# A change to a kernel

A Trainium2 kernel in raw Bass. Each change is traced through the code before it is run; then its result is given, and at the end why.

## The inputs

From the reference program:

~~~python
kernel_name = 'mk_seq_postln_d2_jaxref_r8_1ddf5a'
~~~

The reference program's inputs, by name, type and shape:

~~~text
L0_attn_x: float32 [2, 512, 512]
L0_attn_Wqk_w: float32 [128, 512]
L0_attn_Wqk_b: float32 [128]
L0_attn_Wv_w: float32 [64, 512]
L0_attn_Wv_b: float32 [64]
L0_attn_Wo_w: float32 [512, 64]
L0_attn_Wo_b: float32 [512]
L0_ffn_w1: float32 [1792, 512]
L0_ffn_w1_scale: float32 [14, 4]
L0_ffn_w3: float32 [1792, 512]
L0_ffn_w3_scale: float32 [14, 4]
L0_ffn_w2: float32 [512, 1792]
L0_ffn_w2_scale: float32 [4, 14]
L1_attn_wq: float32 [512, 512]
L1_attn_bq: float32 [512]
L1_attn_wk: float32 [512, 512]
L1_attn_bk: float32 [512]
L1_attn_wv: float32 [512, 512]
L1_attn_bv: float32 [512]
L1_attn_wl: float32 [512, 512]
L1_attn_bl: float32 [512]
L1_ffn_gate_w: float32 [1376, 512]
L1_ffn_up_w: float32 [1376, 512]
L1_ffn_down_w: float32 [512, 1376]
L1_ffn_gate_scale: float32 []
L1_ffn_up_scale: float32 []
L1_ffn_down_scale: float32 []
~~~

## The kernel

This version passes the check below. Parts that the changes do not touch are left out, as marked.

~~~python
from contextlib import ExitStack
import concourse.bass as bass
from concourse import mybir
P = 128
B, N, D = 2, 512, 512
T = B * N
TILES = T // P
TB = N // P
KC = D // P
H0, E0 = 8, 8
HD0 = H0 * E0
H1, E1 = 32, 16
J0 = 1792 // P
J1 = (1376 + P - 1) // P
EARLY = 4
LATE = 5
STACK_ON_VECTOR = 1
OT_ON_VECTOR = (2, 3, 4, 5)
EPS = 1e-5
PARTS = 3
ROWS = PARTS * PARTS * E0
STACK = 96
RAW = 2
RING = 8
UNITS = 3 * J0 + 3 * KC + 3 * J1
U_DOWN0, U_QKV1, U_GU1, U_DOWN1 = 2 * J0, 3 * J0, 3 * J0 + 3 * KC, 3 * J0 + 3 * KC + 2 * J1
ALU = mybir.AluOpType
ACT = mybir.ActivationFunctionType
F32, F32R, BF16, I32 = mybir.dt.float32, mybir.dt.float32r, mybir.dt.bfloat16, mybir.dt.int32
AX = mybir.AxisListType
def ring_index(u):
    return u if u < U_QKV1 else u - 3 * KC
def gate_up_order(chunks):
    early = [(j, b) for b in range(B) for j in range(EARLY)]
    return early + [(j, b) for j in range(EARLY, chunks) for b in range(B)]
GU0, GU1 = gate_up_order(J0), gate_up_order(J1)
def build(nc, xT, x, wqkv, bqkv, wo, eye, eye16, units, unit_scale, b1, ffn1_scale, out):
    with ExitStack() as ctx:
        def sb(name, shape, dt=F32, at=ctx):
            return at.enter_context(nc.sbuf_tensor(name, shape, dt))
        def sem(name):
            return ctx.enter_context(nc.semaphore(name))
        banks = [ctx.enter_context(nc.psum_tensor(f"banks{i}", [P, 2, 512], F32)) for i in range(4)]
# ... lines 44 to 49 left out
        ident = sb("ident", [P, P])
        ident16 = sb("ident16", [P, P], BF16)
        uscale = sb("uscale", [P, 3 * J0, KC])
        fscale = sb("fscale", [P, 3])
        z = sb("z", [P, 2, D])
        sg = sb("sg", [P, 2, N])
# ... lines 56 to 62 left out
        QT = [None, None]
        KT = [None, None]
        Qst = [None, None]
        V0 = [None, None]
        QT[0] = sb("QT0", [P, H0, N], BF16, s0)
        KT[0] = sb("KT0", [P, H0, N], BF16, s0)
        Qst[0] = sb("Qst0", [P, TB, H0, STACK], BF16, s0)
        Kst = sb("Kst", [P, TB, H0, STACK], BF16, s0)
        V0[0] = sb("V00", [P, TB, H0, 32], F32, s0)
        QT[1] = sb("QT1", [P, H0, N], BF16, s0)
        KT[1] = sb("KT1", [P, H0, N], BF16, s0)
        Qst[1] = sb("Qst1", [P, TB, H0, STACK], BF16, s0)
        V0[1] = sb("V01", [P, TB, H0, 32], F32, s0)
        w_qkv = sb("w_qkv", [P, KC, 192], F32, s0)
        b_qkv = sb("b_qkv", [P, 192], F32, s0)
        w_o = sb("w_o", [P, D], F32, s0)
        qkv = sb("qkv", [P, TB, 192], F32, s0)
        smax = sb("smax", [P, TB, H0], F32, s0)
        srest = sb("srest", [P, TB, H0], F32, s0)
        OT = sb("OT", [P, 4, 256], F32, s0)
        o_rec = sb("o_rec", [P, 2, TB, 4], F32, s0)
        o_norm = sb("o_norm", [P, TB, P], F32, s0)
        oT = sb("oT", [P, N], F32, s0)
        with ExitStack() as s0x:
            xT0 = sb("xT0", [P, KC, T], F32, s0x)
            part = sb("part", [P, PARTS, 2, TB, HD0], BF16, s0x)
            rest = sb("rest", [P, 2, TB, HD0], F32, s0x)
        PT = [sb(f"PT{i}", [P, 4, TB, 256], F32, s0) for i in range(2)]
        s0.close()
        with ExitStack() as s1:
            hid0 = sb("hid0", [P, J0, 2, T], F32R, s1)
        with ExitStack() as s2:
            w_qkv1 = sb("w_qkv1", [P, 3, KC, 2, D], F32R, s2)
            bias1 = sb("bias1", [P, 3, D], F32, s2)
            qpad = sb("qpad", [P, H1, 32], F32, s2)
            kpad = sb("kpad", [P, H1, 32], F32, s2)
            qT = sb("qT", [P, 32, H1], F32, s2)
            kT = sb("kT", [P, 32, H1], F32, s2)
            kbd = sb("kbd", [P, 32, 4, H1], F32, s2)
            vs = sb("vs", [P, E1, H1], F32, s2)
            vT = sb("vT", [P, 2, 32, E1], F32, s2)
            vbd = sb("vbd", [P, 32, 4, E1 + 1], F32, s2)
            mx1 = sb("mx1", [P, 32], F32, s2)
            pr = sb("pr", [P, 32, 32], F32, s2)
            prT = sb("prT", [P, 32, 32], F32, s2)
            rec1 = sb("rec1", [P, 32], F32, s2)
            cn = sb("cn", [P, E1, 32], F32, s2)
            ctx1 = sb("ctx1", [P, H1, E1], F32, s2)
        with ExitStack() as s3:
            hid1 = sb("hid1", [P, J1, 2, T], F32R, s3)
        got = {n: sem("got_" + n) for n in
               ("wqkv", "bqkv", "xT0", "xT1", "eye", "x", "wo", "uscale", "fscale", "bias1")}
        raw_in = [sem(f"raw_in{i}") for i in range(RAW)]
        w_ready = sem("w_ready")
        pool_init = sem("pool_init")
        dve_stack, act_stack = sem("dve_stack"), sem("act_stack")
        pool_v = sem("pool_v")
        pool_parts = sem("pool_parts")
        pool_pads = sem("pool_pads")
        pool_step = sem("pool_step")
        pool_rstd, pool_ve = sem("pool_rstd"), sem("pool_ve")
        pe_qkv0 = sem("pe_qkv0")
        pe_T = sem("pe_T")
        pe_S = sem("pe_S")
        pe_W = sem("pe_W")
        pe_ST = sem("pe_ST")
        pe_PV = sem("pe_PV")
        pe_OT = sem("pe_OT")
        pe_oT = sem("pe_oT")
        pe_y = sem("pe_y")
        pe_xT = sem("pe_xT")
        pe_G = sem("pe_G")
        pe_U = sem("pe_U")
# ... lines 136 to 164 left out
        def unit_used(r):
            layer = r >= U_QKV1
            k = r - layer * U_QKV1
            chunks, order, base = (J0, J1)[layer], (GU0, GU1)[layer], layer * len(GU0)
            if k < 2 * chunks:
                return (pe_G, pe_U)[k % 2], base + order.index((k // 2, B - 1)) + 1
            if k - 2 * chunks < chunks - LATE:
                return pe_down, layer * (J0 - LATE) + k - 2 * chunks + 1
            return pe_y, (2 + layer) * TILES
        def stack_read(n):
            if n == STACK_ON_VECTOR:
                return dve_T, 1
            return act_T, n + 1 - (n > STACK_ON_VECTOR)
        def output_read(u):
            if u in OT_ON_VECTOR:
                return dve_OT, OT_ON_VECTOR.index(u) + 1
            return act_OT, u + 1 - sum(v < u for v in OT_ON_VECTOR)
        def place(rows, a, qk):
            v = rows.rearrange("p t h (i j e) -> p (t h) i j e", i=PARTS, j=PARTS)
            return v[:, :, :, a, :] if qk else v[:, :, a, :, :]
        def spread(a, qk):
            src = part[:, a, qk].rearrange("p t (h e) -> p (t h) e", e=E0)
            return src.unsqueeze(2).to_broadcast([P, TB * H0, PARTS, E0])
        def bank0(t):
            return t % 2 if t < TB else t
        def gate_up_banks(layer, k):
            return (2, 3) if layer == 0 or k % 2 else (0, 1)
        def bank16(i):
            return bank[i].bitcast(BF16)
        block = ctx.enter_context(nc.Block())
        @block.sync
        def _(sp):
            sp.dma_start(w_qkv[:], wqkv).then_inc(got["wqkv"], 16)
            sp.dma_start(xT0[:, :, 0:N], xT[0]).then_inc(got["xT0"], 16)
            sp.dma_start(b_qkv[:], bqkv.partition_broadcast(P)).then_inc(got["bqkv"], 16)
            sp.dma_start(xT0[:, :, N:], xT[1]).then_inc(got["xT1"], 16)
            sp.dma_start(ident[:], eye).then_inc(got["eye"], 16)
            sp.dma_start(ident16[:], eye16).then_inc(got["eye"], 16)
            sp.dma_start(uscale[:], unit_scale.partition_broadcast(P)).then_inc(got["uscale"], 16)
            sp.dma_start(w_o[:], wo).then_inc(got["wo"], 16)
            sp.dma_start(x_tok[:], x.rearrange("(t p) d -> p t d", p=P)).then_inc(got["x"], 16)
            sp.dma_start(fscale[:], ffn1_scale.partition_broadcast(P)).then_inc(got["fscale"], 16)
            for u in range(UNITS):
                if u >= RAW:
                    sp.wait_ge(w_ready, u - RAW + 1)
                sp.dma_start(raw[:, u % RAW, :], units[u]).then_inc(raw_in[u % RAW], 16)
                if u == U_QKV1 + 3 * KC - 1:
                    sp.wait_ge(pe_y, 2 * TILES)
                    sp.dma_start(bias1[:], b1.partition_broadcast(P)).then_inc(got["bias1"], 16)
            for t in range(TILES):
                sp.wait_ge(dve_xn, 3 * TILES + t + 1)
                sp.dma_start(out[t * P:(t + 1) * P, :], x_tok[:, t, :]).then_inc(out_done, 16)
            sp.wait_ge(out_done, 16 * TILES)
        @block.gpsimd
        def _(pool):
            ms = nc.gpsimd.memset
            steps = [0]
            def step(ins):
                steps[0] += 1
                ins.then_inc(pool_step, 1)
                pool.wait_ge(pool_step, steps[0])
            def inverse_deviation(n):
                pool.wait_ge(dve_var, n + 1)
                if n >= 2:
                    pool.wait_ge(dve_xn, n - 1)
                nc.gpsimd.tensor_tensor(rstd[:, n % 2:n % 2 + 1], mv[:, n % 2, 1:2], half[:], ALU.pow)\
                    .then_inc(pool_rstd, 1)
            ms(ones[:], 1.0)
            ms(half[:], -0.5)
            ms(Kst[:, :, :, ROWS:ROWS + 3], 1.0)
            ms(Kst[:, :, :, ROWS + 3:STACK], 0.0)
            for b in range(B):
                ms(Qst[b][:, :, :, ROWS:STACK], 0.0)
                ms(V0[b][:, :, :, E0:E0 + 1], 1.0)
                ms(V0[b][:, :, :, E0 + 1:], 0.0)
            ms(o_norm[:, :, HD0:HD0 + 1], 1.0)
            step(ms(o_norm[:, :, HD0 + 1:], 0.0))
            for a in (QT[0], KT[0], QT[1]):
                step(ms(a[STACK:P, :, :].bitcast(F32), 0.0))
            ms(KT[1][STACK:P, :, :].bitcast(F32), 0.0).then_inc(pool_init, 1)
            pool.wait_ge(pool_init, 1)
            for b in range(B):
                pool.wait_ge(dve_qkv0, TB * (b + 1))
                nc.gpsimd.tensor_copy(V0[b][:, :, :, 0:E0],
                                      qkv[:, :, 2 * HD0:].rearrange("p t (h e) -> p t h e", e=E0)).then_inc(pool_v, 1)
            pool.wait_ge(dve_stack, 1)
            pool.wait_ge(act_stack, 1)
            qk = qkv[:, :, 0:2 * HD0].rearrange("p t (q x) -> p q t x", q=2)
            step(nc.gpsimd.tensor_copy(part[:, 0], qk))
# ... lines 254 to 256 left out
            nc.gpsimd.tensor_copy(part[:, 2], rest[:]).then_inc(pool_parts, 1)
            pool.wait_ge(got["uscale"], 16)
            for u in range(UNITS):
                if u == RING:
# ... lines 261 to 264 left out
                if u == U_GU1:
# ... lines 266 to 275 left out
                    pool.wait_ge(pool_pads, 2)
                    pool.wait_ge(got["bias1"], 16)
                if U_GU1 <= u < U_GU1 + TILES:
                    s = u - U_GU1
                    pool.wait_ge(act_ve, s + 1)
                    v = vs[:].rearrange("p e h -> p h e")
                    nc.gpsimd.tensor_tensor(v, v, bias1[:, 2, :].rearrange("p (h e) -> p h e", e=E1),
                                            ALU.add).then_inc(pool_ve, 1)
                    if s >= 2:
# ... lines 285 to 289 left out
                if U_QKV1 <= u < U_GU1:
                    k = u - U_QKV1
                    dst = w_qkv1[:, k // KC, k % KC]
                    if k % 2 == 0:
                        pool.wait_ge(pe_down, k // 2 + 1)
                else:
                    r = ring_index(u)
                    dst = ring[:, r % RING]
                    if r >= RING:
                        pool.wait_ge(*unit_used(r - RING))
                pool.wait_ge(raw_in[u % RAW], 16 * (u // RAW + 1))
                scale = uscale[:, u, :] if u < U_QKV1 else ones[:]
                by = scale.unsqueeze(2).to_broadcast([P, KC, P])
                w, hi, lo = (a.rearrange("p (c m) -> p c m", c=KC) for a in (w, dst[:, 0, :], dst[:, 1, :]))
                ins = nc.gpsimd.tensor_tensor(hi, w, by, ALU.mult)
                if u < U_QKV1:
                    ins = nc.gpsimd.tensor_tensor(w, w, by, ALU.mult)
                step(ins)
                nc.gpsimd.tensor_tensor(lo, w, hi.bitcast(F32), ALU.subtract).then_inc(w_ready, 1)
            for n in range(3 * TILES, 4 * TILES):
                inverse_deviation(n)
        @block.tensor
        def _(pe):
            def split_product(psum, sh, sl, mh, ml, first, last):
                nc.tensor.matmul(psum, sh, mh, start=first, stop=False)
                nc.tensor.matmul(psum, sh, ml, start=False, stop=False)
                return nc.tensor.matmul(psum, sl, mh, start=False, stop=last)
            def project0(t):
                if t == 0:
                    pe.wait_ge(got["wqkv"], 16)
                if t % TB == 0:
                    pe.wait_ge(got[f"xT{t // TB}"], 16)
                if t >= 2:
                    pe.wait_ge(dve_qkv0, t - 1)
                for c in range(KC):
                    mm = nc.tensor.matmul(bank[t % 2][:, 0:192], xT0[:, c, t * P:(t + 1) * P], w_qkv[:, c, :],
                                          start=(c == 0), stop=(c == KC - 1))
                mm.then_inc(pe_qkv0, 1)
            def transpose_stack(b, fills):
                if b == 0:
                    pe.wait_ge(got["eye"], 32)
                for i in fills:
                    n = 8 * b + i
                    if i < 2:
                        pe.wait_ge(dve_stack if n == 0 else act_stack, b + 1)
                    if n >= 6:
                        pe.wait_ge(*stack_read(n - 6))
                    src = (Kst, Qst[b])[i % 2]
                    for hh in range(2):
                        for t in range(TB):
                            c = hh * N + t * P
                            mm = nc.tensor.transpose(bank16(2 + n % 6)[0:STACK, c:c + P],
                                                     src[:, t, 2 * (i // 2) + hh, :], ident16[:])
                    mm.then_inc(pe_T, 1)
            def scores_for_max(b, tiles):
                for i in tiles:
                    h, t = divmod(i, TB)
                    n = b * H0 * TB + i
                    if n == 0:
                        pe.wait_ge(pool_init, 1)
                    if i % (2 * TB) == 0:
                        pe.wait_ge(*stack_read(8 * b + h))
                        pe.wait_ge(*stack_read(8 * b + h + 1))
                    if n >= 2:
                        pe.wait_ge(dve_max, n - 1)
                    nc.tensor.matmul(bank[n % 2], QT[b][:, h, t * P:(t + 1) * P], KT[b][:, h, :],
                                     start=True, stop=True).then_inc(pe_S, 1)
            def transpose_max(b, i):
                pe.wait_ge(dve_mparts, b + 1)
                if b == 0:
                    pe.wait_ge(*stack_read(11))
                if i >= 2:
                    pe.wait_ge((act_W, dve_W)[b], i - 1)
                for hh in range(2):
                    for t in range(TB):
                        c = hh * N + t * P
                        mm = nc.tensor.transpose(bank16((6, 0)[b] + i % 2)[64:STACK, c:c + P],
                                                 Qst[b][:, t, 2 * i + hh, 64:STACK], ident16[:])
                mm.then_inc(pe_W, 1)
            def scores_transposed(u, i):
                b, g, half = u // 4, u // 2 % 2, u % 2
                n = 4 * u + i
                if n % 2 == 0 and half == 0:
                    pe.wait_ge((act_W, dve_W)[b], (4 * g + i) // 2 + 1)
                if n >= 2:
                    pe.wait_ge(act_exp, n - 1)
                for kt in range(TB):
                    mm = nc.tensor.matmul(
                        banks[1 + n % 2][:, kt // 2, (kt % 2) * 256:(kt % 2) * 256 + 256],
                        KT[b][:, 4 * g + i, kt * P:(kt + 1) * P],
                        QT[b][:, 4 * g + i, half * 256:(half + 1) * 256], start=True, stop=True)
                mm.then_inc(pe_ST, 1)
            def weigh_values(u, kt):
                b, g = u // 4, u // 2 % 2
# ... lines 384 to 388 left out
                for i in range(4):
                    mm = nc.tensor.matmul(bank[6 + u % 2][32 * i:32 * i + 32, 0:256],
                                          V0[b][:, kt, 4 * g + i, :], PT[u % 2][:, i, kt, :],
                                          start=(kt == 0), stop=(kt == TB - 1), skip_group_check=True)
                if kt == TB - 1:
                    mm.then_inc(pe_PV, 1)
            def output_to_tokens(b):
                if b == 0:
                    pe.wait_ge(dve_W, 4)
                else:
                    pe.wait_ge(act_exp, 32)
                for u in range(4 * b, 4 * b + 4):
                    pe.wait_ge(*output_read(u))
                for g in range(2):
                    for t in range(TB):
                        mm = nc.tensor.transpose(bank[(0, 4)[b] + g][:, t * P:(t + 1) * P],
                                                 OT[:, 2 * g + t // 2, (t % 2) * P:(t % 2) * P + P], ident[:])
                    mm.then_inc(pe_OT, 1)
            def output_to_features(b):
                pe.wait_ge(dve_on, 2 * b + 2)
                pe.wait_ge(pool_init, 1)
                for t in range(TB):
                    mm = nc.tensor.transpose(bank[(0, 4)[b]][:, t * P:(t + 1) * P], o_norm[:, t, :], ident[:])
                mm.then_inc(pe_oT, 1)
            def output_product(t):
                if t % TB == 0:
                    pe.wait_ge(act_oT, t // TB + 1)
                if t == 0:
                    pe.wait_ge(got["wo"], 16)
                if t in (2, 3):
                    pe.wait_ge(dve_xl, t - 1)
                c = (t % TB) * P
                nc.tensor.matmul(bank[bank0(t)], oT[:, c:c + P], w_o[:], start=True, stop=True).then_inc(pe_y, 1)
            def transpose_x(layer, t, to):
                n = layer * TILES + t
                pe.wait_ge(dve_xn, n + 1)
                if layer == 2 and t > 0:
                    pe.wait_ge(*((dve_xl, n) if t < 5 else (dve_sub, TILES) if t < 7 else (dve_cn, TILES)))
                for c in range(KC):
                    mm = nc.tensor.transpose(bank[to][:, c * P:(c + 1) * P], x_tok[:, t, c * P:(c + 1) * P], ident[:])
                mm.then_inc(pe_xT, 1)
            def gate_up(layer, k):
                j, b = (GU0, GU1)[layer][k]
                kk = k + layer * len(GU0)
                u = (0, U_GU1)[layer] + 2 * j
                if j == 0:
                    ready = (0, 2 * TILES)[layer] + TB * (b + 1)
                    pe.wait_ge(dve_xl, ready)
                if k == 0 and layer == 0:
                    pe.wait_ge(act_exp, 4 * 8)
                if k == 0 and layer == 1:
                    pe.wait_ge(dve_ke, TILES)
                if k == 1 and layer == 1:
                    pe.wait_ge(act_ve, TILES)
                    pe.wait_ge(dve_xl, 2 * TILES + 5)
                g, up = gate_up_banks(layer, k)
                for what, psum, done, free in ((0, bank[g], pe_G, act_silu), (1, bank[up], pe_U, dve_h)):
                    pe.wait_ge(w_ready, u + what + 1)
                    if layer == 0 and k >= 1:
                        pe.wait_ge(free, kk)
                    if layer == 1 and k >= 2:
                        pe.wait_ge(free, kk - 1)
                    w = ring[:, ring_index(u + what) % RING].rearrange("p s (c m) -> p s c m", c=KC)
                    cols = slice(b * N, (b + 1) * N)
                    for c in range(KC):
                        mm = split_product(psum, w[:, 0, c, :], w[:, 1, c, :], xh[:, c, cols], xl[:, c, cols],
                                           c == 0, c == KC - 1)
                    mm.then_inc(done, 1)
            def down_chunk(layer, j, t):
                chunks = (J0, J1)[layer]
                hid = (hid0, hid1)[layer]
                w = ring[:, ring_index((U_DOWN0, U_DOWN1)[layer] + j) % RING]
                cols = slice(t * P, (t + 1) * P)
                return split_product(bank[t], hid[:, j, 0, cols], hid[:, j, 1, cols], w[:, 0, :], w[:, 1, :],
                                     j == 0, j == chunks - 1)
            def down(layer, between):
                chunks = (J0, J1)[layer]
                base = layer * len(GU0)
                order = ([6, 7, 0, 1, 4, 5, 2, 3], [4, 5, 6, 7, 0, 1, 2, 3])[layer]
                for j in range(chunks - LATE):
                    pe.wait_ge(w_ready, (U_DOWN0, U_DOWN1)[layer] + j + 1)
                    pe.wait_ge(dve_hl, base + max(k for k, x in enumerate((GU0, GU1)[layer]) if x[0] == j) + 1)
                    for t in order:
                        if layer == 1 and j == 0 and t == 0:
                            pe.wait_ge(act_silu, base + 2 * chunks - 1)
                        if layer == 1 and j == 0 and t == 1:
                            pe.wait_ge(dve_h, base + 2 * chunks - 1)
                        if j == 0 and t == order[-2]:
                            pe.wait_ge(act_silu, base + 2 * chunks)
                        if j == 0 and t == order[-1]:
                            pe.wait_ge(dve_h, base + 2 * chunks)
                        mm = down_chunk(layer, j, t)
                    mm.then_inc(pe_down, 1)
                pe.wait_ge(dve_hl, base + 2 * chunks)
                pe.wait_ge(w_ready, (U_DOWN0, U_DOWN1)[layer] + chunks)
                for t in range(TILES):
                    for j in range(chunks - LATE, chunks):
                        mm = down_chunk(layer, j, t)
                    mm.then_inc(pe_y, 1)
                    between(t)
            def project1(t):
                cols = slice(t * P, (t + 1) * P)
                if t == 0:
                    pe.wait_ge(w_ready, U_GU1)
# ... lines 493 to 495 left out
                for i, (done, free) in enumerate(((pe_q1, dve_qe), (pe_k1, dve_ke), (pe_v1, act_ve))):
                    if t:
                        pe.wait_ge(free, t)
                    for c in range(KC):
                        sh, sl = xh[:, c, cols], xl[:, c, cols]
                        mm = split_product(bank[i], sh, sl, w_qkv1[:, i, c, 0, :], w_qkv1[:, i, c, 1, :],
                                           c == 0, c == KC - 1)
                    mm.then_inc(done, 1)
            def scores1(t):
                pe.wait_ge(dve_qT, t + 1)
                pe.wait_ge(act_kbd, t + 1)
                if t == 0:
                    pe.wait_ge(dve_xl, TILES + 6)
                if t:
                    pe.wait_ge(dve_sub, t)
                for s in range(8):
                    for j in range(4):
                        i = 4 * s + j
                        mm = nc.tensor.matmul(bank[4 + s // 4][32 * j:32 * j + 32, (s % 4) * P:(s % 4 + 1) * P],
                                              qT[:, i, :], kbd[:, i, :, :], start=True, stop=True,
                                              skip_group_check=True)
                mm.then_inc(pe_S1, 1)
            def context1(t):
                pe.wait_ge(dve_prT, t + 1)
                pe.wait_ge(act_vbd, t + 1)
                if t == 0:
                    pe.wait_ge(dve_xl, 2 * TILES)
                    pe.wait_ge(pool_pads, 2)
                if t:
                    pe.wait_ge(dve_cn, t)
                W = 4 * (E1 + 1)
                for s in range(8):
                    for g in range(4):
                        mm = nc.tensor.matmul(bank[6 + s // 4][32 * g:32 * g + 32, (s % 4) * W:(s % 4 + 1) * W],
                                              prT[:, 4 * s + g, :], vbd[:, 4 * s + g, :, :], start=True, stop=True,
                                              skip_group_check=True)
                mm.then_inc(pe_C1, 1)
            for t in range(TILES):
                project0(t)
            transpose_stack(0, range(8))
            for h in range(H0):
                scores_for_max(0, range(4 * h, 4 * h + 4))
                if 3 <= h < 7:
                    transpose_stack(1, range(2 * h - 6, 2 * h - 4))
            scores_for_max(1, range(4))
            for i in range(4):
                transpose_max(0, i)
                scores_for_max(1, range(4 + 2 * i, 6 + 2 * i))
            for u in range(4):
                for i in range(4):
                    scores_transposed(u, i)
                    n = 12 + 2 * (4 * u + i)
                    scores_for_max(1, range(n, min(n + 2, 32)))
                    if u:
                        weigh_values(u - 1, i)
                    if u == 3:
                        transpose_max(1, i)
            for u in range(4, 8):
                for i in range(4):
                    scores_transposed(u, i)
                    weigh_values(u - 1, i)
                    if (u, i) == (5, 0):
                        output_to_tokens(0)
                    if (u, i) == (5, 2):
                        output_to_features(0)
# ... lines 561 to 575 left out
            for t in range(TB, TILES):
                output_product(t)
            gate_up(0, 0)
            gate_up(0, 1)
            transpose_x(0, 4, 4)
            transpose_x(0, 5, 5)
            gate_up(0, 2)
            transpose_x(0, 6, 6)
            transpose_x(0, 7, 7)
            for k in range(3, len(GU0)):
                gate_up(0, k)
            def after_down0(t):
                if t >= 3 and t % 2 == 1:
                    transpose_x(1, t - 3, t - 3)
                    transpose_x(1, t - 2, t - 2)
            down(0, after_down0)
            for s in range(TILES):
                project1(s)
                if s == 0:
                    transpose_x(1, 6, 6)
                    transpose_x(1, 7, 7)
                if s >= 1:
                    scores1(s - 1)
                if s >= 3:
                    transpose_x(2, s - 3, 3)
                if s >= 2:
                    context1(s - 2)
            gate_up(1, 0)
            scores1(7)
            context1(6)
            gate_up(1, 1)
            context1(7)
            transpose_x(2, 5, 4)
            gate_up(1, 2)
            transpose_x(2, 6, 5)
            transpose_x(2, 7, 6)
            for k in range(3, len(GU1)):
                gate_up(1, k)
            down(1, lambda t: None)
        @block.scalar
        def _(act):
            def stack_q(b):
                act.wait_ge(*((dve_parts, 1), (pool_parts, 1))[b])
                if b == 0:
                    act.wait_ge(pool_init, 1)
                for a in range(PARTS):
                    ins = nc.scalar.copy(place(Qst[b][:, :, :, 0:ROWS], a, 0), spread(a, 0))
                ins.then_inc(act_stack, 1)
            def stack_k1():
                act.wait_ge(pool_parts, 1)
                act.wait_ge(pe_T, 7)
                for a in range(PARTS):
                    nc.scalar.copy(place(Kst[:, :, :, 0:ROWS], a, 1), spread(a, 1))
            def evacuate_stack(n):
                act.wait_ge(pe_T, n + 1)
                b, i = divmod(n, 8)
                h = i // 2 * 2
                dst = (KT, QT)[i % 2][b][0:STACK, h:h + 2, :]
                nc.scalar.copy(dst, bank16(2 + n % 6)[0:STACK, :].rearrange("p (h n) -> p h n", h=2)).then_inc(act_T, 1)
            def evacuate_max0(i):
                act.wait_ge(pe_W, i + 1)
                nc.scalar.copy(QT[0][64:STACK, 2 * i:2 * i + 2, :],
                               bank16(6 + i % 2)[64:STACK, :].rearrange("p (h n) -> p h n", h=2))\
                    .then_inc(act_W, 1)
            def exponential(u, i):
                if u >= 2 and i == 0:
                    act.wait_ge(pe_PV, u - 1)
                n = 4 * u + i
                act.wait_ge(pe_ST, n + 1)
                nc.scalar.activation(PT[u % 2][:, i].rearrange("p k n -> p (k n)"),
                                     banks[1 + n % 2][:].rearrange("p k n -> p (k n)"), ACT.Exp).then_inc(act_exp, 1)
            def evacuate_output(u):
                act.wait_ge(pe_PV, u + 1)
                if u >= 4:
                    act.wait_ge(pe_OT, 2)
                nc.scalar.copy(OT[:, u % 4, :], bank[6 + u % 2][:, 0:256]).then_inc(act_OT, 1)
            def evacuate_oT(b):
                act.wait_ge(pe_oT, b + 1)
                nc.scalar.copy(oT[:], bank[(0, 4)[b]]).then_inc(act_oT, 1)
            def x_hi(n, bk):
                act.wait_ge(pe_xT, n + 1)
                t = n % TILES
                nc.scalar.copy(xh[:, :, t * P:(t + 1) * P],
                               bank[bk].rearrange("p (c n) -> p c n", c=KC)).then_inc(act_xh, 1)
            def hidden(layer, k):
                kk = k + layer * len(GU0)
                j, b = (GU0, GU1)[layer][k]
                act.wait_ge(pe_G, kk + 1)
                if kk >= 2:
                    act.wait_ge(dve_h, kk - 1)
                if layer and k == 0:
                    act.wait_ge(got["fscale"], 16)
                nc.scalar.activation(sg[:, kk % 2, :], bank[gate_up_banks(layer, k)[0]], ACT.Silu,
                                     scale=fscale[:, 0:1] if layer else 1.0).then_inc(act_silu, 1)
                act.wait_ge(dve_h, kk + 1)
                nc.scalar.copy((hid0, hid1)[layer][:, j, 0, b * N:(b + 1) * N], hf[:, kk % 2, :]).then_inc(act_hh, 1)
            stack_q(0)
            for n in range(8):
                if n != STACK_ON_VECTOR:
                    evacuate_stack(n)
            stack_k1()
            stack_q(1)
            for n in range(8, 16):
                evacuate_stack(n)
            for i in range(4):
                evacuate_max0(i)
            for u in range(4):
                for i in range(4):
                    exponential(u, i)
                if 1 <= u < 3:
                    evacuate_output(u - 1)
            for u in range(4, 8):
                for i in range(4):
                    exponential(u, i)
                    if (u, i) == (5, 2):
                        evacuate_oT(0)
                    if (u, i) == (7, 0):
                        x_hi(0, 0)
# ... lines 694 to 705 left out
            x_hi(7, 7)
            for k in range(3, len(GU0)):
                hidden(0, k)
            for t in range(TILES):
                x_hi(TILES + t, t)
            def k_blocks(t):
                act.wait_ge(dve_kT, t + 1)
                if t == 0:
                    act.wait_ge(pool_pads, 2)
                else:
                    act.wait_ge(pe_S1, t)
                for g in range(4):
                    rows = slice(32 * g, 32 * g + 32)
                    ins = nc.scalar.copy(kbd[rows, :, g, :], kT[rows])
                ins.then_inc(act_kbd, 1)
            def v_blocks(t):
                act.wait_ge(dve_vT, t + 1)
                if t == 0:
                    act.wait_ge(pool_pads, 2)
                else:
                    act.wait_ge(pe_C1, t)
                for j in range(4):
                    to = vbd[32 * j:32 * j + 32].rearrange("p (s g) i e -> p s g i e", g=4)
                    for g in range(4):
                        ins = nc.scalar.copy(to[:, :, g, j, 0:E1],
                                             vT[32 * g:32 * g + 32, t % 2].rearrange("p (s i) e -> p s i e", i=4)[:, :, j, :])
                ins.then_inc(act_vbd, 1)
            def evacuate_v(t):
                act.wait_ge(pe_v1, t + 1)
                if t == 0:
                    act.wait_ge(pe_y, 2 * TILES)
                else:
                    act.wait_ge(dve_vT, t)
                nc.scalar.copy(vs[:].rearrange("p e h -> p h e"),
                               bank[2].rearrange("p (h e) -> p h e", e=E1)).then_inc(act_ve, 1)
            def exp1(t):
                act.wait_ge(dve_sub, t + 1)
                nc.scalar.activation(pr[:], pr[:], ACT.Exp, scale=E1 ** -0.5).then_inc(act_E1, 1)
            for s in range(TILES):
# ... lines 745 to 759 left out
            x_hi(2 * TILES + 7, 6)
            for k in range(3, len(GU1)):
                hidden(1, k)
        @block.vector
        def _(dve):
            tt, ts = nc.vector.tensor_tensor, nc.vector.tensor_scalar
            steps = [0]
            def step(ins):
                steps[0] += 1
                ins.then_inc(dve_step, 1)
                dve.wait_ge(dve_step, steps[0])
            def evacuate_qkv(t):
                if t == 0:
                    dve.wait_ge(got["bqkv"], 16)
                if t == TB:
                    dve.wait_ge(pool_v, 1)
                dve.wait_ge(pe_qkv0, t + 1)
                tt(qkv[:, t % TB, :], bank[t % 2][:, 0:192], b_qkv[:], ALU.add).then_inc(dve_qkv0, 1)
            def split_qk0():
                dve.wait_ge(dve_qkv0, TB)
                qk = qkv[:, :, 0:2 * HD0].rearrange("p t (q x) -> p q t x", q=2)
                step(nc.vector.tensor_copy(part[:, 0], qk))
                step(tt(rest[:], qk, part[:, 0], ALU.subtract))
                step(nc.vector.tensor_copy(part[:, 1], rest[:]))
                step(tt(rest[:], rest[:], part[:, 1], ALU.subtract))
                nc.vector.tensor_copy(part[:, 2], rest[:]).then_inc(dve_parts, 1)
            def stack_k0():
                dve.wait_ge(dve_parts, 1)
                dve.wait_ge(pool_init, 1)
                for a in range(PARTS):
                    ins = nc.vector.tensor_copy(place(Kst[:, :, :, 0:ROWS], a, 1), spread(a, 1))
                ins.then_inc(dve_stack, 1)
            def evacuate_stack0():
                dve.wait_ge(pe_T, STACK_ON_VECTOR + 1)
                nc.vector.tensor_copy(QT[0][0:STACK, 0:2, :],
                                      bank16(2 + STACK_ON_VECTOR)[0:STACK, :].rearrange("p (h n) -> p h n", h=2))\
                    .then_inc(dve_T, 1)
            def maxima(b, h):
                if b == 1 and h == 0:
                    dve.wait_ge(dve_mparts, 1)
                for t in range(TB):
                    n = (b * H0 + h) * TB + t
                    dve.wait_ge(pe_S, n + 1)
                    nc.vector.tensor_reduce(smax[:, t, h:h + 1], bank[n % 2], AX.X, ALU.max,
                                            negate=True).then_inc(dve_max, 1)
            def split_max(b):
                dve.wait_ge(dve_max, 32 * (b + 1))
                if b:
                    dve.wait_ge(dve_mparts, 1)
                if b == 0:
                    dve.wait_ge(pool_init, 1)
                to = [Qst[b][:, :, :, ROWS + a] for a in range(PARTS)]
                step(nc.vector.tensor_copy(to[0], smax[:]))
                step(tt(srest[:], smax[:], to[0], ALU.subtract))
                step(nc.vector.tensor_copy(to[1], srest[:]))
                step(tt(srest[:], srest[:], to[1], ALU.subtract))
                nc.vector.tensor_copy(to[2], srest[:]).then_inc(dve_mparts, 1)
            def evacuate_max1(i):
                dve.wait_ge(pe_W, 4 + i + 1)
                nc.vector.tensor_copy(QT[1][64:STACK, 2 * i:2 * i + 2, :],
                                      bank16(i % 2)[64:STACK, :].rearrange("p (h n) -> p h n", h=2))\
                    .then_inc(dve_W, 1)
            def evacuate_output(u):
                dve.wait_ge(pe_PV, u + 1)
                if u >= 4:
                    dve.wait_ge(pe_OT, 2)
                nc.vector.tensor_copy(OT[:, u % 4, :], bank[6 + u % 2][:, 0:256]).then_inc(dve_OT, 1)
            def normalise_output(b):
                if b == 0:
                    dve.wait_ge(pool_init, 1)
                else:
                    dve.wait_ge(dve_on, 2)
                    dve.wait_ge(pe_oT, 1)
# ... lines 833 to 841 left out
            def x_lo(n, bk):
                dve.wait_ge(act_xh, n + 1)
                t = n % TILES
                tt(xl[:, :, t * P:(t + 1) * P], bank[bk].rearrange("p (c n) -> p c n", c=KC),
                   xh[:, :, t * P:(t + 1) * P].bitcast(F32), ALU.subtract).then_inc(dve_xl, 1)
            def add_residual(n, src):
                layer, t = divmod(n, TILES)
                zz = z[:, n % 2, :]
                if layer != 2:
                    dve.wait_ge(pe_y, n + 1 - (TILES if layer == 3 else 0))
                if n == 0:
                    dve.wait_ge(got["x"], 16)
                elif n >= 2:
                    dve.wait_ge(dve_xn, n - 1)
                if layer == 3:
                    ins = nc.vector.scalar_tensor_tensor(out=zz, in0=src, scalar=fscale[:, 2:3], in1=x_tok[:, t, :],
                                                         op0=ALU.mult, op1=ALU.add)
                else:
                    ins = tt(zz, src, x_tok[:, t, :], ALU.add)
                ins.then_inc(dve_z, 1)
# ... lines 862 to 865 left out
                step(nc.vector.bn_aggr(mv[:, n % 2, :], stats[:, n % 2, :]))
                ts(mv[:, n % 2, 1:2], mv[:, n % 2, 1:2], EPS, None, ALU.add).then_inc(dve_var, 1)
            def normalise(n):
                dve.wait_ge(dve_var, n + 1)
                dve.wait_ge(pool_rstd, n + 1)
                ts(x_tok[:, n % TILES, :], z[:, n % 2, :], mv[:, n % 2, 0:1], rstd[:, n % 2:n % 2 + 1],
                   ALU.subtract, ALU.mult).then_inc(dve_xn, 1)
            def layernorm_pair(n, banks_):
                add_residual(n, bank[banks_[0]])
                add_residual(n + 1, bank[banks_[1]])
                normalise(n)
                normalise(n + 1)
            def hidden(layer, k):
# ... lines 879 to 887 left out
                else:
                    if k == 0:
                        dve.wait_ge(got["fscale"], 16)
                    nc.vector.scalar_tensor_tensor(out=h, in0=bank[gate_up_banks(1, k)[1]], scalar=fscale[:, 1:2], in1=sg[:, kk % 2, :],
                                                   op0=ALU.mult, op1=ALU.mult).then_inc(dve_h, 1)
# ... lines 893 to 939 left out
            def evacuate1(t, i):
                if t == 0:
                    dve.wait_ge(got["bias1"], 16)
                    dve.wait_ge(pool_pads, 1)
                else:
                    dve.wait_ge((dve_qT, dve_kT)[i], t)
                dve.wait_ge((pe_q1, pe_k1)[i], t + 1)
                tt((qpad, kpad)[i][:, :, 0:E1], bank[i].rearrange("p (h e) -> p h e", e=E1),
                   bias1[:, i, :].rearrange("p (h e) -> p h e", e=E1), ALU.add).then_inc((dve_qe, dve_ke)[i], 1)
            def turn_qk(t):
                dve.wait_ge(dve_ke, t + 1)
                if t:
                    dve.wait_ge(pe_S1, t)
                nc.vector.transpose(qT[:].rearrange("p i h -> p h i"), qpad[:]).then_inc(dve_qT, 1)
                if t:
                    dve.wait_ge(act_kbd, t)
                nc.vector.transpose(kT[:].rearrange("p i h -> p h i"), kpad[:]).then_inc(dve_kT, 1)
            def turn_v(t):
                dve.wait_ge(pool_ve, t + 1)
                if t >= 2:
                    dve.wait_ge(act_vbd, t - 1)
                nc.vector.transpose(vT[:, t % 2].rearrange("p i e -> p e i"), vs[:]).then_inc(dve_vT, 1)
            def softmax1(t):
                dve.wait_ge(pe_S1, t + 1)
                if t:
                    dve.wait_ge(dve_sub, t)
                    dve.wait_ge(dve_prT, t)
                s = banks[2][:].rearrange("p b (i h) -> p (b i) h", h=H1)
                step(nc.vector.tensor_reduce(mx1[:], s, AX.X, ALU.max))
                tt(pr[:], s, mx1[:].unsqueeze(2).to_broadcast([P, 32, H1]), ALU.subtract).then_inc(dve_sub, 1)
            def turn_probs(t):
                dve.wait_ge(act_E1, t + 1)
                if t:
                    dve.wait_ge(pe_C1, t)
                nc.vector.transpose(prT[:], pr[:]).then_inc(dve_prT, 1)
# ... lines 975 to 1026 left out
def kernel(L0_attn_x, L0_attn_Wqk_w, L0_attn_Wqk_b, L0_attn_Wv_w, L0_attn_Wv_b, L0_attn_Wo_w, L0_attn_Wo_b,
# ... lines 1028 to 1037 left out
    def chunked(w):
        return w.reshape(-1, P, w.shape[1]).transpose(1, 0, 2)
    def columns(w, chunks):
        w = np.asarray(w)
        full = np.zeros((chunks * P, w.shape[1]), f)
        full[:w.shape[0]] = w
        return full.reshape(chunks, P, KC, P).transpose(0, 3, 2, 1).reshape(chunks, P, 512)
    def rows(w, chunks):
        w = np.asarray(w)
        full = np.zeros((chunks * P, w.shape[0]), f)
        full[:w.shape[1]] = w.T
        return full.reshape(chunks, P, w.shape[0])
    def paired(a, b):
        return np.stack([a, b], 1).reshape(-1, P, 512)
# ... lines 1052 to 1058 left out
    wo = np.zeros((P, D), f)
    wo[:HD0] = np.asarray(L0_attn_Wo_w).T
    wo[HD0] = np.asarray(L0_attn_Wo_b)
# ... lines 1062 to 1077 left out
    aps = {k: nc.dram_tensor(k, v.shape, mybir.dt.from_np(v.dtype), kind="ExternalInput").ap()
           for k, v in arrays.items()}
    out = nc.dram_tensor("out", (T, D), F32, kind="ExternalOutput").ap()
    build(nc, out=out, **aps)
    got = run_bass_kernel_spmd(nc, [arrays], core_ids=[0])
    return got.results[0]["out"].reshape(B, N, D)
~~~

## The check

Each version is built for the chip and then run in the instruction-level simulator with its race detector on. The run must end, and the outputs must be finite and agree with the reference within bounds. A version can fail by a data race, a semaphore race, a deadlock, NaN or inf, wrong values, a read of memory that it has not written, or a refusal by the build. The simulator fills memory that was never written with NaN and refuses most reads of bytes that still belong to an earlier tile. The race detector takes semaphore waits and drains, with what follows from them, as order. Queue order serves between TensorE's matmuls and transposes, except in the row-tile case below; on another engine it does not order a compute instruction's write after an earlier compute instruction's read, whatever the distance. It also counts as data races, when nothing orders them, two engines on one PSUM bank and 32-partition quadrant, reads included; two matmuls from different row tiles of one tiling mode into one bank and quadrant; and two Pool instructions in which different Q7 cores both read or both write the same 16 partitions, the cores being counted from each operand's start partition. A wait on an engine's compute instruction covers its earlier compute instructions. Most reads of SBUF or PSUM bytes last written under another tensor's name are refused, padding included.

## Change 1, to the kernel above

~~~diff
--- before.py
+++ after.py
@@ -111,7 +111,7 @@
         with ExitStack() as s3:
             hid1 = sb("hid1", [P, J1, 2, T], F32R, s3)
         got = {n: sem("got_" + n) for n in
-               ("wqkv", "bqkv", "xT0", "xT1", "eye", "x", "wo", "uscale", "fscale", "bias1")}
+               ("wqkv", "bqkv", "xT0a", "xT0b", "xT1", "eye", "x", "wo", "uscale", "fscale", "bias1")}
         raw_in = [sem(f"raw_in{i}") for i in range(RAW)]
         w_ready = sem("w_ready")
         pool_init = sem("pool_init")
@@ -194,8 +194,9 @@
         block = ctx.enter_context(nc.Block())
         @block.sync
         def _(sp):
-            sp.dma_start(w_qkv[:], wqkv).then_inc(got["wqkv"], 16)
-            sp.dma_start(xT0[:, :, 0:N], xT[0]).then_inc(got["xT0"], 16)
+            for i in range(2):
+                cols = slice(i * N // 2, (i + 1) * N // 2)
+                sp.dma_start(xT0[:, :, cols], xT[0][:, :, cols]).then_inc(got[f"xT0{'ab'[i]}"], 16)
             sp.dma_start(b_qkv[:], bqkv.partition_broadcast(P)).then_inc(got["bqkv"], 16)
             sp.dma_start(xT0[:, :, N:], xT[1]).then_inc(got["xT1"], 16)
             sp.dma_start(ident[:], eye).then_inc(got["eye"], 16)
@@ -317,29 +318,28 @@
             def project0(t):
                 if t == 0:
                     pe.wait_ge(got["wqkv"], 16)
-                if t % TB == 0:
-                    pe.wait_ge(got[f"xT{t // TB}"], 16)
+                if t in (0, 2, TB):
+                    pe.wait_ge(got[("xT0a", "xT0b", "xT1")[t // 2]], 16)
                 if t >= 2:
                     pe.wait_ge(dve_qkv0, t - 1)
                 for c in range(KC):
                     mm = nc.tensor.matmul(bank[t % 2][:, 0:192], xT0[:, c, t * P:(t + 1) * P], w_qkv[:, c, :],
                                           start=(c == 0), stop=(c == KC - 1))
                 mm.then_inc(pe_qkv0, 1)
-            def transpose_stack(b, fills):
-                if b == 0:
+            def transpose_stack(b, i, hh):
+                n = 8 * b + i
+                if n == 0 and hh == 0:
                     pe.wait_ge(got["eye"], 32)
-                for i in fills:
-                    n = 8 * b + i
-                    if i < 2:
-                        pe.wait_ge(dve_stack if n == 0 else act_stack, b + 1)
-                    if n >= 6:
-                        pe.wait_ge(*stack_read(n - 6))
-                    src = (Kst, Qst[b])[i % 2]
-                    for hh in range(2):
-                        for t in range(TB):
-                            c = hh * N + t * P
-                            mm = nc.tensor.transpose(bank16(2 + n % 6)[0:STACK, c:c + P],
-                                                     src[:, t, 2 * (i // 2) + hh, :], ident16[:])
+                if i < 2 and hh == 0:
+                    pe.wait_ge(dve_stack if n == 0 else act_stack, b + 1)
+                if n >= 6 and hh == 0:
+                    pe.wait_ge(*stack_read(n - 6))
+                src = (Kst, Qst[b])[i % 2]
+                for t in range(TB):
+                    c = hh * N + t * P
+                    mm = nc.tensor.transpose(bank16(2 + n % 6)[0:STACK, c:c + P],
+                                             src[:, t, 2 * (i // 2) + hh, :], ident16[:])
+                if hh == 1:
                     mm.then_inc(pe_T, 1)
             def scores_for_max(b, tiles):
                 for i in tiles:
@@ -427,7 +427,7 @@
                 for c in range(KC):
                     mm = nc.tensor.transpose(bank[to][:, c * P:(c + 1) * P], x_tok[:, t, c * P:(c + 1) * P], ident[:])
                 mm.then_inc(pe_xT, 1)
-            def gate_up(layer, k):
+            def gate_up(layer, k, between=lambda: None):
                 j, b = (GU0, GU1)[layer][k]
                 kk = k + layer * len(GU0)
                 u = (0, U_GU1)[layer] + 2 * j
@@ -454,6 +454,8 @@
                         mm = split_product(psum, w[:, 0, c, :], w[:, 1, c, :], xh[:, c, cols], xl[:, c, cols],
                                            c == 0, c == KC - 1)
                     mm.then_inc(done, 1)
+                    if what == 0:
+                        between()
             def down_chunk(layer, j, t):
                 chunks = (J0, J1)[layer]
                 hid = (hid0, hid1)[layer]
@@ -532,11 +534,12 @@
                 mm.then_inc(pe_C1, 1)
             for t in range(TILES):
                 project0(t)
-            transpose_stack(0, range(8))
-            for h in range(H0):
-                scores_for_max(0, range(4 * h, 4 * h + 4))
-                if 3 <= h < 7:
-                    transpose_stack(1, range(2 * h - 6, 2 * h - 4))
+            for i in range(16):
+                transpose_stack(0, i // 2, i % 2)
+            for i in range(H0 * TB):
+                scores_for_max(0, range(i, i + 1))
+                if 12 <= i < 28:
+                    transpose_stack(1, (i - 12) // 2, i % 2)
             scores_for_max(1, range(4))
             for i in range(4):
                 transpose_max(0, i)
@@ -601,15 +604,14 @@
                 if s >= 2:
                     context1(s - 2)
             gate_up(1, 0)
-            scores1(7)
+            gate_up(1, 1, lambda: scores1(7))
             context1(6)
-            gate_up(1, 1)
             context1(7)
             transpose_x(2, 5, 4)
             gate_up(1, 2)
             transpose_x(2, 6, 5)
-            transpose_x(2, 7, 6)
-            for k in range(3, len(GU1)):
+            gate_up(1, 3, lambda: transpose_x(2, 7, 6))
+            for k in range(4, len(GU1)):
                 gate_up(1, k)
             down(1, lambda t: None)
         @block.scalar
@@ -669,6 +671,7 @@
                                      scale=fscale[:, 0:1] if layer else 1.0).then_inc(act_silu, 1)
                 act.wait_ge(dve_h, kk + 1)
                 nc.scalar.copy((hid0, hid1)[layer][:, j, 0, b * N:(b + 1) * N], hf[:, kk % 2, :]).then_inc(act_hh, 1)
+            act.dma_start(w_qkv[:], wqkv).then_inc(got["wqkv"], 16)
             stack_q(0)
             for n in range(8):
                 if n != STACK_ON_VECTOR:
~~~

### Trace

1. The diff, hunk by hunk.
   - `got` loses "xT0" and gains "xT0a" and "xT0b", one semaphore more.
   - SP drops the `w_qkv` load and splits the load of `xT0[:, :, 0:N]` into columns 0:256 and 256:512.
   - `project0` waits at t in (0, 2, 4).
   - `transpose_stack` takes one fill and one half.
   - `gate_up` gains `between`, called after the gate half.
   - The PE start loop interleaves half fills of batch 1 after single score tiles.
   - The PE tail runs scores1(7) inside gate_up(1, 1), context1(6) after it, and transpose_x(2, 7, 6) inside gate_up(1, 3).
   - ACT issues the `w_qkv` load.

2. Loads. `cols = slice(i * N // 2, (i + 1) * N // 2)` gives 0:256 and 256:512, each KC=4 runs per partition on 128 partitions, source and destination alike. Each DMA has its own semaphore, raised by 16 and waited at 16. `("xT0a", "xT0b", "xT1")[t // 2]` gives index 0, 1, 2 for t = 0, 2, 4. Tile t=1 reads columns 128:256, covered by a; t=2 starts at 256, covered by b; t=3 ends at 512; t=4 waits for xT1. No name "xT0" remains among the printed waits.

3. The `w_qkv` load on ACT. `act.dma_start(w_qkv[:], wqkv).then_inc(got["wqkv"], 16)` is the only increment of that semaphore, and t=0 waits for 16. The Trainium skill's DMA page counts the ACT queue among the hardware-generated DMAs, for plain copies as well. The load has no wait before it and precedes `stack_q(0)`, which needs dve_parts, so no cycle arises. PE's wait covers the landing, and later users of the space come after PE's reads as before.

4. Fills of batch 0. `for i in range(16): transpose_stack(0, i // 2, i % 2)` gives fills 0,0,1,1,...,7,7. The waits fire at hh == 0: eye at n=0, dve_stack 1 at n=0, act_stack 1 at n=1, stack_read(0) at n=6 and stack_read(1) at n=7. pe_T rises at hh == 1, eight times. The order and count equal those of the old loop.

5. Fills of batch 1. After tile 12 comes (12-12)//2 = 0 with hh 0, after tile 13 fill 0 hh 1, after tile 14 fill 1 hh 0; after tile 27 fill 7 hh 1. The parity i % 2 agrees with hh because 12 is even. Fill 0 is n=8, bank 2+2=4, waits act_stack 2 and stack_read(2). Fill 7 is n=15, bank 5, waits stack_read(9). Score tiles use banks 0 and 1, so halves and scores never share a bank.

6. Does the earlier wait for act_stack 2, now after tile 12 rather than 15, close a cycle? act_stack 2 needs ACT to finish the batch 0 evacuations (all pe_T 1 to 8 already issued), then pool_parts and pe_T 7. Pool needs both stacks at 1 and dve_qkv0 8, which needs project0(7), issued earlier. None of the printed steps needs score tiles 13 to 15. The vector engine's main order is left out, but the old code already let PE stop at tile 15 for act_stack 2, and only maxima of batch 0 consume tiles 13 to 15. If the vector placed an evacuation of qkv tiles after such a maximum, it would matter; stack_q(0) and pool_init aside, that order is unseen. With `pe.wait_ge(dve_qkv0, t - 1)` project0(7) needs only dve_qkv0 6, while banks 0 and 1 are then overwritten by scores, whose `n >= 2` wait says nothing of qkv for n=0 and 1. Score 0 writes bank 0 only after stack_read(0) and (1), so the vector must have read tiles 6 and 7 before evacuate_stack0 for the old code to be ordered, which puts the qkv evacuations before the maxima. The suspicion closes.

7. `i % (2 * TB) == 0` still fires at i = 0, 8, 16, 24 with one-tile ranges, since it tests i itself. At i=16 stack_read(4) and stack_read(5) are batch 0 fills. `pe.wait_ge(dve_max, n - 1)` is untouched.

8. gate_up(1, 1): k=1 is (j, b) = (1, 0), banks (2, 3), u = U_GU1+2. Its waits are act_ve 8, dve_xl 21 and w_ready U_GU1+3, then U_GU1+4 for the up half; neither half waits for `free` since k < 2. Bank 2 was last read by evacuate_v(7), closed by act_ve 8; bank 3 by x_lo(20), closed by dve_xl 21. scores1(7) then writes banks 4 and 5 after dve_sub 7, between two closed accumulation groups in other banks. Its outputs take column tiles at 32*j with full K, so no row tile is involved.

9. scores1(7) now stands behind dve_xl 21 and act_ve 8. Can either need scores1(7)? x_lo(20) needs pe_xT 21 from transpose_x(2, 4, 3), issued at s=7; that needs dve_xn 21, hence pool_rstd 21 and context1(4), issued at s=6. Pool's units through U_GU1+7 have `unit_used` values pe_y 16 (r-RING from U_QKV1-8, k = 34 to 41, beyond 28+9 from k=37; the earlier k name pe_down), all past. So the data do not depend on scores1(7). Only queue position could, such as x_hi(20) on ACT after exp1(7), or x_lo(20) on the vector after softmax1(7). Those loops are among the left-out lines. PE's transposes at s=3..7 pair with x 0..4, which suits an x_hi/x_lo in the same trip, but this is not shown.

10. context1(6) and context1(7) now follow the up half of gate_up(1, 1). That half needs w_ready U_GU1+4, from pool trip s=3, which needs act_ve 4 and early deviations. Nothing there depends on context1(6). Banks 6 and 7 keep `pe.wait_ge(dve_cn, t)`.

11. gate_up(1, 3): kk=31, banks (2, 3), gate waits w_ready U_GU1+7 and act_silu 30. Silu 30 is hidden(1, 1), and ACT runs hidden(1, k) for k < 3 before `x_hi(2 * TILES + 7, 6)`, since the later loop starts at 3. The copy in ACT's hidden(1, 2) waits dve_h 31, so the vector's hidden(1, 0..2) must precede x_lo(23). No cycle with transpose_x(2, 7, 6). Its bank 6 is freed by dve_cn 8. The gate reads columns 0:512 of xh and xl, while x_hi(23) writes 896:1024. `range(4, len(GU1))` drops no k, and k=4 with b=1 still waits dve_xl 24.

12. Weighing. Operands, semaphore counts and banks all close. The riskiest new order is scores1(7) behind `pe.wait_ge(dve_xl, 2 * TILES + 5)`; its data chain ends in context1(4) and transpose_x(2, 4, 3), both issued earlier. A deadlock remains possible only through unseen queue positions, such as those of x_hi(20) and x_lo(20). For bank 3 that same wait closes the access. The forecast is a pass.

Verdict before the run: it passes the check (chance of passing: 75 in 100).

### Result

The version passed the check.

## Why change 1 passed

A near version failed with a semaphore race:

~~~text
SemaphoreRace: PE (I-885) waits for semaphore $102 got_xT0 >= 16, which can be met by SP (I-52) (incremented it to 16) and also by SP (I-53) (incremented it to 32): on hardware the wait may pass after either.
~~~

From that version to this one:

~~~diff
--- before.py
+++ after.py
@@ -112,5 +112,5 @@
             hid1 = sb("hid1", [P, J1, 2, T], F32R, s3)
         got = {n: sem("got_" + n) for n in
-               ("wqkv", "bqkv", "xT0", "xT1", "eye", "x", "wo", "uscale", "fscale", "bias1")}
+               ("wqkv", "bqkv", "xT0a", "xT0b", "xT1", "eye", "x", "wo", "uscale", "fscale", "bias1")}
         raw_in = [sem(f"raw_in{i}") for i in range(RAW)]
         w_ready = sem("w_ready")
@@ -195,6 +195,7 @@
         @block.sync
         def _(sp):
-            for t in range(0, TB, 2):
-                sp.dma_start(xT0[:, :, t * P:(t + 2) * P], xT[0][:, :, t * P:(t + 2) * P]).then_inc(got["xT0"], 16)
+            for i in range(2):
+                cols = slice(i * N // 2, (i + 1) * N // 2)
+                sp.dma_start(xT0[:, :, cols], xT[0][:, :, cols]).then_inc(got[f"xT0{'ab'[i]}"], 16)
             sp.dma_start(b_qkv[:], bqkv.partition_broadcast(P)).then_inc(got["bqkv"], 16)
             sp.dma_start(xT0[:, :, N:], xT[1]).then_inc(got["xT1"], 16)
@@ -318,8 +319,6 @@
                 if t == 0:
                     pe.wait_ge(got["wqkv"], 16)
-                if t % TB == 0:
-                    pe.wait_ge(got[f"xT{t // TB}"], 16)
-                if t == 2:
-                    pe.wait_ge(got["xT0"], 32)
+                if t in (0, 2, TB):
+                    pe.wait_ge(got[("xT0a", "xT0b", "xT1")[t // 2]], 16)
                 if t >= 2:
                     pe.wait_ge(dve_qkv0, t - 1)
~~~

The change splits the load of `xT0[:, :, 0:N]` into two DMAs that are both in flight, with nothing between them on SP. The easiest break is their completion signal. Here each half has its own semaphore, through `.then_inc(got[f"xT0{'ab'[i]}"], 16)`, and `project0` waits for the matching one: `got[("xT0a", "xT0b", "xT1")[t // 2]]` at t = 0, 2 and 4. Tiles 0 and 1 read columns 0:256, tiles 2 and 3 read 256:512, so each wait covers exactly the columns read after it.

The near version raised one semaphore, `got["xT0"]`, from both DMAs and let tile 0 wait for 16. The message names that wait on PE: it can be met by either SP DMA, I-52 or I-53. The rule comes from the message. The DMA page gives the hardware ground: the engines of a DMA finish independently, so two DMAs in flight on one semaphore can together fill the count before the first has landed, and it asks for one semaphore per in-flight slot. The near version's later wait for 32 covered tiles 2 and 3, not tiles 0 and 1. The harm on a chip is not run.

The trace in hindsight. The forecast was right. Step 2 decided it: separate semaphores, each raised by 16 and waited at 16, with the columns matched to the tiles. It did not spell out the shared-semaphore hazard.
The unit count of step 9 holds: "k = 34 to 41, beyond 28+9 from k=37; the earlier k name pe_down". U_QKV1 is 42, so k = 34 to 41 holds, and J0 - LATE is 9, so the test k - 28 < 9 makes k = 34 to 36 pe_down; those numbers stand.

Steps 6 and 9 left the queue order on the vector engine and ACT open because lines are left out; step 6 argued partly from the old code. The pass settles both doubts for the simulator.

To carry over. When one DMA is split into several in flight at once, check that each piece has its own semaphore, or that the only wait is for the full total, and that each wait covers the columns read after it.
